# A change to a kernel

A Trainium2 kernel in raw Bass. Each change is traced through the code before it is run; then its result is given, and at the end why.

## The inputs

From the reference program:

~~~python
kernel_name = 'mk_macaron_d1_jaxref_r8_6e67dc'
_drawn_inputs = setup_inputs
def setup_inputs(seed: int=0):
    np.random.seed(seed)
    _w = jnp.asarray
    def _L0_attn_setup():
        import jax, jax.numpy as jnp
        import numpy as np
        import math
        B, S, D_IN, D_KQ, D_OUT = (4, 256, 128, 128, 128)
        key = jax.random.key(seed)
        ks = jax.random.split(key, 7)
        sc = 0.02
        return {'x': jax.random.normal(ks[0], (B, S, D_IN), jnp.float32), 'Wq': jax.random.normal(ks[1], (D_KQ, D_IN), jnp.float32) * sc, 'bq': jax.random.normal(ks[2], (D_KQ,), jnp.float32) * sc, 'Wk': jax.random.normal(ks[3], (D_KQ, D_IN), jnp.float32) * sc, 'bk': jax.random.normal(ks[4], (D_KQ,), jnp.float32) * sc, 'Wv': jax.random.normal(ks[5], (D_OUT, D_IN), jnp.float32) * sc, 'bv': jax.random.normal(ks[6], (D_OUT,), jnp.float32) * sc}
    _L0_attn_in = _L0_attn_setup()
    def _L0_ffn_setup():
        import jax, jax.numpy as jnp
        import numpy as np
        N_HEADS = 4
        key = jax.random.key(seed)
        k1, k2, k3, k4 = jax.random.split(key, 4)
        dmodel, n_experts, expert_size = (128, 64, 128)
        B, S = (4, 256)
        x = jax.random.normal(k1, (B, S, dmodel), dtype=jnp.float32)
        expert_sel = jax.random.normal(k2, (n_experts, dmodel), dtype=jnp.float32) * dmodel ** (-0.5)
        keys = jax.random.normal(k3, (n_experts, dmodel, expert_size), dtype=jnp.float32) * dmodel ** (-0.5)
        values = jax.random.normal(k4, (n_experts, expert_size, dmodel), dtype=jnp.float32) * (n_experts * expert_size) ** (-0.5)
        return {'x': x, 'expert_sel': expert_sel, 'keys': keys, 'values': values}
    _L0_ffn_in = _L0_ffn_setup()
    _d = {'L0_attn_x': _L0_attn_in['x'], 'L0_attn_Wq': _L0_attn_in['Wq'], 'L0_attn_bq': _L0_attn_in['bq'], 'L0_attn_Wk': _L0_attn_in['Wk'], 'L0_attn_bk': _L0_attn_in['bk'], 'L0_attn_Wv': _L0_attn_in['Wv'], 'L0_attn_bv': _L0_attn_in['bv'], 'L0_ffn_expert_sel': _L0_ffn_in['expert_sel'], 'L0_ffn_keys': _L0_ffn_in['keys'], 'L0_ffn_values': _L0_ffn_in['values']}
    _x0 = _d['L0_attn_x']
    _d['L0_attn_x'] = jax.random.normal(jax.random.fold_in(jax.random.key(seed), 1), (4, 1024, 128), dtype=_x0.dtype)
    del _x0
    return _d
def setup_inputs(seed=0):
    import zlib
    import numpy as np
    out = dict(_drawn_inputs(seed))
    spreads = {}
    factors = {'L0_attn_Wq': 8.0, 'L0_attn_bq': 22.081, 'L0_attn_Wk': 8.0, 'L0_attn_bk': 64.0}
    for name, (base, spread) in spreads.items():
        noise = np.random.default_rng([zlib.crc32(name.encode()), seed]).standard_normal(out[name].shape)
        drawn = base * np.exp(spread * noise) if base else spread * noise
        out[name] = jnp.asarray(drawn.astype(out[name].dtype))
    for name, factor in factors.items():
        out[name] = (out[name] * factor).astype(out[name].dtype)
    return out
~~~

## The kernel

This version passes the check below. Parts that the changes do not touch are left out, as marked.

~~~python
import concourse.bass as bass
from concourse import mybir
from contextlib import ExitStack
import math
class SelfSync:
    def __init__(self, eng, sem):
        self.eng, self.sem, self.count, self.loop_part = eng, sem, 0, None
    def did(self, instruction):
        instruction.then_inc(self.sem, 1)
        self.count += 1
    def wait(self):
        self.eng.wait_ge(self.sem, self.count if self.loop_part is None else self.loop_part + self.count)
def moe_attention_macaron_kernel(nc, x, Wq, bq, Wk, bk, Wv, bv, expert_sel, keys, values, out):
    fp32, bf16 = mybir.dt.float32, mybir.dt.bfloat16
    i32, u32 = mybir.dt.int32, mybir.dt.uint32
    ALU, ACT, AX = mybir.AluOpType, mybir.ActivationFunctionType, mybir.AxisListType
    P = 128
    B, S, D = x.shape
    E = keys.shape[0]
    TOP = 4
    NT = B * S // P
    HALVES = 2
    HT = NT // HALVES
    ROUTES = 2 * HALVES
    CH = 4
    RC = HT // CH
    BT = S // P
    BC = BT // CH
    SG = 4
    NG = -(-(HT * TOP + E - 1) // SG)
    SLOTS = NG * SG * P
    UN = 4
    YR = 8
    EPS = 1e-5
    SCALE = 1.0 / math.sqrt(D)
    NEVER = -3.0e38
    LOGIT_CAP = 17.5
    ROUTE_BASE = [0, RC, 2 * RC + 2 * BC, 3 * RC + 4 * BC]
    ATT_BASE = [2 * RC, 3 * RC + 2 * BC]
    x_t = x.rearrange("b (t p) d -> p (b t) d", p=P)
    out_t = out.rearrange("b (t p) d -> p (b t) d", p=P)
    ctx = ExitStack()
    with ctx:
        def sb(name, shape, dt=fp32):
            return ctx.enter_context(nc.sbuf_tensor(name, shape, dt))
        def pb(name, shape, dt=fp32):
            return ctx.enter_context(nc.psum_tensor(name, shape, dt))
        def sem(name):
            return ctx.enter_context(nc.semaphore(name))
        Xs = [nc.dram_tensor(f"sorted_in_{h}", [SLOTS, D], fp32).ap() for h in range(HALVES)]
        Ys = [nc.dram_tensor(f"sorted_out_{h}", [SLOTS, D], fp32).ap() for h in range(HALVES)]
# ... lines 52 to 63 left out
        ident = sb("ident", [P, P])
        ident_b = sb("ident_b", [P, P], bf16)
        later = sb("later", [P, P], bf16)
        before = sb("before", [P, P], bf16)
# ... lines 68 to 76 left out
        eps_c = sb("eps_c", [P, 1])
        w_in = sb("w_in", [P, 4, D])
        wT = sb("wT", [P, 4, P])
        bq_c = sb("bq_c", [P, 1])
        bq_s = sb("bq_s", [P, 1])
# ... lines 82 to 89 left out
        QT = sb("QT", [P, 2, S])
        KT = sb("KT", [P, 2, S])
        V = xin[:, :, :, :].rearrange("p u q d -> p (u q) d").rearrange("p (a b) d -> p a b d", a=2)
        Pm = sb("Pm", [P, 2, S])
        PT = sb("PT", [P, 2, S])
# ... lines 95 to 102 left out
        prod = sb("prod", [P, E, HT])
        pair = prod[:, :, :].rearrange("p e t -> p (e t)").bitcast(bf16).rearrange("p (j e t) -> p j e t", j=2, e=E)
        mask = sb("mask", [P, E, HT], bf16)
        runs = sb("runs", [P, E, HT], bf16)
        slot = sb("slot", [P, HT, 8])
        pos = sb("pos", [P, NT, TOP], u32)
# ... lines 109 to 125 left out
        bank45 = pb("bank45", [P, 2, 512])
        bank67 = pb("bank67", [P, 2, 512])
        x_in = [sem(f"x_in{c}") for c in range(NT // CH)]
        w_loaded = sem("w_loaded")
        keys_loaded = sem("keys_loaded")
        vals_loaded = sem("vals_loaded")
        filled = [sem(f"filled{h}") for h in range(HALVES)]
        zero_ready = sem("zero_ready")
        const_ready = sem("const_ready")
        pool_self = sem("pool_self")
        w_turned = sem("w_turned")
        w_ready = sem("w_ready")
        stats_ready = sem("stats_ready")
        ln_ready = sem("ln_ready")
        rstd_ready = sem("rstd_ready")
        shift_ready = sem("shift_ready")
        normed = sem("normed")
        turned = sem("turned")
        nT_ready = sem("nT_ready")
        chunk_mm = sem("chunk_mm")
# ... lines 146 to 155 left out
        owner_ready = sem("owner_ready")
        rank_mm = sem("rank_mm")
        pos_ready = sem("pos_ready")
# ... lines 159 to 182 left out
        def tile_of(buf, t):
            return buf[:, bass.ds(t, 1), :].rearrange("p o d -> p (o d)")
# ... lines 185 to 197 left out
        def _(sp):
            for c in range(NT // CH):
                sp.dma_start(res[:, c * CH:(c + 1) * CH, :], x_t[:, c * CH:(c + 1) * CH, :]).then_inc(x_in[c], 16)
            sp.wait_ge(zero_ready, 1)
            rows = P * zero.shape[1] // D
            for h in range(HALVES):
                for k in range(SLOTS // rows):
                    sp.dma_start(Xs[h][k * rows:(k + 1) * rows, :].rearrange("(p a) d -> p (a d)", p=P),
                                 zero[:, :]).then_inc(filled[h], 16)
                if h == 0:
                    sp.dma_start(keys_sb[:, :, :], keys.rearrange("k d e -> d k e")).then_inc(keys_loaded, 16)
                    sp.dma_start(vals_sb[:, :, :], values.rearrange("k e v -> e k v")).then_inc(vals_loaded, 16)
            for r in range(ROUTES):
                h = r % HALVES
                n0 = r * NG
                def load(g, n, s):
                    if not isinstance(n, int) or n >= UN:
                        sp.wait_ge(slots_turned, n - (UN - 1))
                    sp.dma_start(xin[:, s, :, :], Xs_g[h][bass.ds(g, 1)].rearrange("o p q d -> (o p) q d")
                                 if not isinstance(g, int) else Xs_g[h][g]).then_inc(xin_loaded[s], 16)
                def store(g, n, s):
                    sp.wait_ge(y_ready, n + 1)
                    sp.dma_start(Ys_g[h][bass.ds(g, 1)].rearrange("o p q d -> (o p) q d")
                                 if not isinstance(g, int) else Ys_g[h][g],
                                 yout[:, s, :, :]).then_inc(y_stored[s], 16)
                sp.wait_ge(scattered[h], 16 * TOP * HT * (r // HALVES + 1))
                if r >= HALVES:
                    sp.wait_ge(combined, HT * (r - HALVES + 1))
                    sp.wait_ge(z_added, 2 * BT * (NT // HT))
                for g in range(UN + 2):
                    load(g, n0 + g, g % UN)
                turns = (NG - UN - 2) // UN
                with sp.Fori(0, turns) as i:
                    for u in range(UN):
                        load(i * UN + (UN + 2 + u), i * UN + (n0 + UN + 2 + u), (2 + u) % UN)
                        store(i * UN + u, i * UN + (n0 + u), u % 2)
                for g in range(turns * UN, NG):
                    if g + UN + 2 < NG:
                        load(g + UN + 2, n0 + g + UN + 2, (g + UN + 2) % UN)
                    store(g, n0 + g, g % 2)
            for c in range(NT // CH):
                sp.wait_ge(combined, NT + (c + 1) * CH)
                sp.dma_start(out_t[:, c * CH:(c + 1) * CH, :], res[:, c * CH:(c + 1) * CH, :]).then_inc(out_stored, 16)
            sp.wait_ge(out_stored, 16 * (NT // CH))
        @block.gpsimd
        def _(gp):
            me = SelfSync(gp, pool_self)
            me.did(nc.gpsimd.memset(ident[:, :], 0.0))
            me.did(nc.gpsimd.memset(ident_b[:, :], 0.0))
            me.did(nc.gpsimd.memset(later[:, :], 0.0))
            me.did(nc.gpsimd.memset(before[:, :], 0.0))
            me.did(nc.gpsimd.memset(upto[:, :], 1.0))
            me.did(nc.gpsimd.memset(restart[:, :, :], 1.0))
            me.wait()
            for buf, op, fill, step, mult, n in (
                    (ident, ALU.not_equal, 1.0, -1, 1, P), (ident_b, ALU.not_equal, 1.0, -1, 1, P),
                    (later, ALU.is_ge, NEVER, -1, 1, P), (before, ALU.is_gt, -1.0, 1, -1, P),
                    (upto, ALU.is_ge, 0.0, 1, -1, E)):
                nc.gpsimd.affine_select(out=buf[:, :], in_=buf[:, :], compare_op=op, fill=fill, base=0,
                                        pattern=[[step, n]], channel_multiplier=mult).then_inc(const_ready, 1)
            nc.gpsimd.memset(restart[:, :, 0:1], 0.0).then_inc(const_ready, 1)
            nc.gpsimd.memset(ones_b[:, :], 1.0).then_inc(const_ready, 1)
            nc.gpsimd.memset(tile_rows[:, :], float(P)).then_inc(const_ready, 1)
            nc.gpsimd.memset(eps_c[:, :], EPS).then_inc(const_ready, 1)
            nc.gpsimd.iota(iota_ei[:, :], pattern=[[1, E]], base=0, channel_multiplier=0).then_inc(const_ready, 1)
            nc.gpsimd.iota(iota_ji[:, :], pattern=[[1, NG * SG]], base=0, channel_multiplier=0).then_inc(const_ready, 1)
            def scatter(r):
                h = r % HALVES
                gp.wait_ge(pos_ready, r + 1)
                if r < HALVES:
                    gp.wait_ge(filled[h], 16 * (SLOTS * D // (P * zero.shape[1])))
                else:
                    gp.wait_ge(slots_turned, NG * (r - HALVES + 1))
                for t in range(h * HT, (h + 1) * HT):
                    for k in range(TOP):
                        nc.gpsimd.indirect_dma_start(
                            out=Xs[h], out_offset=bass.IndirectOffsetOnAxis(ap=pos[:, t, k:k + 1], axis=0),
                            in_=xln[:, t, :], in_offset=None).then_inc(scattered[h], 16)
            def gather(r):
                h = r % HALVES
                for s in range(2):
                    gp.wait_ge(y_stored[s], 16 * (NG // 2) * (r + 1))
                for t in range(HT):
                    m = r * HT + t
                    if m >= 2:
                        gp.wait_ge(gathered[m % 2], 16 * TOP * (m // 2))
                    if m >= YR:
                        gp.wait_ge(combined, m - YR + 1)
                    for k in range(TOP):
                        nc.gpsimd.indirect_dma_start(
                            out=yg[:, m % YR, k, :], out_offset=None, in_=Ys[h],
                            in_offset=bass.IndirectOffsetOnAxis(ap=pos[:, h * HT + t, k:k + 1], axis=0),
                        ).then_inc(gathered[m % 2], 16)
            for f in range(2):
                scatter(2 * f)
                scatter(2 * f + 1)
                gather(2 * f)
                gather(2 * f + 1)
        @block.tensor
        def _(pe):
            pe.wait_ge(const_ready, 11)
            pe.wait_ge(w_loaded, 16 * 7)
            for j in range(4):
                n = P if j < 3 else E
                last = nc.tensor.transpose(bank67[:, 0, j * P:j * P + n], w_in[0:n, j, :], ident[0:n, 0:n])
            last.then_inc(w_turned, 1)
            def turn_chunk(idx, s, tile0):
                pe.wait_ge(normed, idx + 1)
                if idx >= 2:
                    pe.wait_ge(nT_ready, idx - 1)
                for q in range(CH):
                    last = nc.tensor.transpose(bank01[:, s, q * P:(q + 1) * P], xln[:, tile0 + q, :], ident[:, :])
                last.then_inc(turned, 1)
            def route(r):
                h = r % HALVES
                def logits(c):
                    idx = ROUTE_BASE[r] + c
                    pe.wait_ge(nT_ready, idx + 1)
                    if r * RC + c >= 2:
                        pe.wait_ge(logits_out, r * RC + c - 1)
                    for q in range(CH):
                        last = nc.tensor.matmul(bank23[:, c % 2, q * E:(q + 1) * E], nT[:, c % 2, q * P:(q + 1) * P],
                                                wT[:, 3, 0:E], start=True, stop=True)
                    last.then_inc(chunk_mm, 1)
                if r == 0:
                    pe.wait_ge(w_ready, 1)
                if r >= HALVES:
                    pe.wait_ge(z_added, 2 * BT * (r - 1))
                for c in range(RC + 1):
                    if c < RC:
                        t0 = h * HT + c * CH
                        turn_chunk(ROUTE_BASE[r] + c, c % 2, t0)
                    if c >= 1:
                        logits(c - 1)
                pe.wait_ge(runs_ready, r + 1)
                nc.tensor.matmul(bank67[0:E, 0, 0:1], runs[:, :, HT - 1], ones_b[:, 0:1],
                                 start=True, stop=True).then_inc(cnt_mm, 1)
                eh = E // 2
                for j in range(2):
                    nc.tensor.matmul(bank45[:, j, :], before[:, :], mask[:, j * eh:(j + 1) * eh, :].rearrange("p e t -> p (e t)"),
                                     start=True, stop=False)
                    nc.tensor.matmul(bank45[:, j, :], ones_b[:, :], runs[:, j * eh:(j + 1) * eh, :].rearrange("p e t -> p (e t)"),
                                     start=False, stop=False)
                pe.wait_ge(tiles_ready, r + 1)
                nc.tensor.matmul(bank67[0:E, 0, 0:1], upto[:, :], tiles_b[:, :], start=True, stop=True).then_inc(end_mm, 1)
                pe.wait_ge(start_ready, r + 1)
                nc.tensor.matmul(bank67[0:1, 1, 0:NG * SG], ones_b[0:E, 0:1], past[:, :],
                                 start=True, stop=True).then_inc(owner_mm, 1)
                for j in range(2):
                    last = nc.tensor.matmul(bank45[:, j, :].rearrange("p (e t) -> p e t", t=HT), tile_rows[:, :],
                                            start_d[:, j * eh:(j + 1) * eh].unsqueeze(2).to_broadcast([E, eh, HT]),
                                            start=False, stop=True)
                last.then_inc(rank_mm, 1)
            def experts(r):
                h = r % HALVES
                regs = [pe.alloc_register(f"pe_owner{r}_{q}") for q in range(SG)]
                pe.wait_ge(owner_ready, r + 1)
                pe.wait_ge(pos_ready, r + 1)
                if r == 0:
                    pe.wait_ge(vals_loaded, 16)
                def turn(n, s, u):
                    pe.wait_ge(xin_loaded[u], u_count(n, u))
                    if not isinstance(n, int) or n >= 2:
                        pe.wait_ge(sxT_ready, n - 1)
                    for q in range(SG):
                        last = nc.tensor.transpose(bank01[:, s, q * P:(q + 1) * P], xin[:, u, q, :], ident[:, :])
                    last.then_inc(slots_turned, 1)
                def u_count(n, u):
                    return (n - u) * (16 // UN) + 16 if not isinstance(n, int) else 16 * (n // UN + 1)
                def first(n, s):
                    pe.wait_ge(sxT_ready, n + 1)
                    pe.wait_ge(keys_staged, n + 1)
                    if not isinstance(n, int) or n >= 2:
                        pe.wait_ge(h_ready, n - 1)
                    for q in range(SG):
                        last = nc.tensor.matmul(bank23[:, s, q * P:(q + 1) * P], wk[:, s, q, :],
                                                sxT[:, s, q * P:(q + 1) * P], start=True, stop=True)
                    last.then_inc(h_mm, 1)
                def second(n, s, g):
                    pe.load(regs, owner[0:1, h, bass.ds(g * SG, SG)])
                    pe.wait_ge(h_ready, n + 1)
                    if not isinstance(n, int) or n >= 2:
                        pe.wait_ge(y_ready, n - 1)
                    for q in range(SG):
                        e = pe.snap(regs[q], min_val=0, max_val=E - 1)
                        last = nc.tensor.matmul(bank45[:, s, q * D:(q + 1) * D], hT[:, s, q * P:(q + 1) * P],
                                                vals_sb[:, bass.ds(e, 1), :].rearrange("p o d -> p (o d)"),
                                                start=True, stop=True)
                    last.then_inc(y_mm, 1)
                def step(g, n, u):
                    if g is None or g + 2 < NG:
                        turn(n + 2, u % 2, (u + 2) % UN)
                    if g is None or (g >= -1 and g + 1 < NG):
                        first(n + 1, (u + 1) % 2)
                    if g is None or g >= 0:
                        second(n, u % 2, n - r * NG)
                skewed(pe, r, step)
            def attend(pair):
# ... lines 396 to 418 left out
                def scores(j):
# ... lines 420 to 427 left out
                    for c in range(-(-w // 512)):
# ... lines 429 to 432 left out
                        if diag:
                            last = nc.tensor.matmul(score_bank[j % 2][:, c, n - P:n], ident_b[:, :], later[:, :],
                                                    start=False, stop=True)
                    last.then_inc(s_mm, 1)
                def turn_probs(j):
                    z, i = pair * 2 * BT + j, j % BT
                    pe.wait_ge(exp_ready, z + 1)
                    if z >= 1:
                        pe.wait_ge(pT_ready, z)
                    for n in range(i + 1):
                        last = nc.tensor.transpose(bank01[:, n // 4, (n % 4) * P:(n % 4 + 1) * P],
                                                   Pm[:, j % 2, n * P:(n + 1) * P], ident[:, :])
                    last.then_inc(p_turned, 1)
                def weigh(j):
                    z, row, i = pair * 2 * BT + j, j // BT, j % BT
                    pe.wait_ge(pT_ready, z + 1)
                    if z >= 2:
                        pe.wait_ge(z_added, z - 1)
                    for n in range(i + 1):
                        last = nc.tensor.matmul(bank23[:, j % 2, 0:D], PT[:, j % 2, n * P:(n + 1) * P], V[:, row, n, :],
                                                start=(n == 0), stop=(n == i))
                    last.then_inc(z_mm, 1)
                scores(0)
                scores(1)
                turn_probs(0)
                for j in range(2 * BT):
                    if j + 2 < 2 * BT:
                        scores(j + 2)
                    if j + 1 < 2 * BT:
                        turn_probs(j + 1)
                    weigh(j)
            route(0)
            route(1)
            experts(0)
            experts(1)
            attend(0)
            route(2)
            attend(1)
            route(3)
            experts(2)
            experts(3)
        @block.scalar
        def _(act):
            nc.scalar.preload_act_table_set("natural_log_exp_and_others")
            for j, w in enumerate((Wq, Wk, Wv, expert_sel)):
                act.dma_start(w_in[0:w.shape[0], j, :], w).then_inc(w_loaded, 16)
            act.dma_start(bq_c[:, :], bq.rearrange("(p o) -> p o", o=1)).then_inc(w_loaded, 16)
            act.dma_start(bk_c[:, :], bk.rearrange("(p o) -> p o", o=1)).then_inc(w_loaded, 16)
            act.dma_start(bv_r[:, :], bv.rearrange("(o d) -> o d", o=1).to_broadcast([P, D])).then_inc(w_loaded, 16)
            act.wait_ge(w_loaded, 16 * 7)
            nc.scalar.mul(bq_s[:, :], bq_c[:, :], SCALE)
            act.wait_ge(w_turned, 1)
            nc.scalar.copy(wT[:, 0:3, :], bank67[:, 0, 0:3 * P].rearrange("p (j n) -> p j n", j=3))
            nc.scalar.copy(wT[:, 3, 0:E], bank67[:, 0, 3 * P:3 * P + E]).then_inc(w_ready, 1)
            def inverse_spread(idx, c):
                act.wait_ge(stats_ready, idx + 1)
                nc.scalar.activation(lnv[:, c, :], var[:, c, :], ACT.Ln, bias=eps_c[:, 0:1]).then_inc(ln_ready, 1)
                act.wait_ge(ln_ready, idx + 1)
                nc.scalar.activation(rstd[:, c, :], lnv[:, c, :], ACT.Exp, scale=-0.5).then_inc(rstd_ready, 1)
            def normalise(idx, c, tile0):
                act.wait_ge(shift_ready, idx + 1)
                for q in range(CH):
                    last = nc.scalar.activation(xln[:, tile0 + q, :], res[:, tile0 + q, :], ACT.Identity,
                                                bias=shift[:, c, q:q + 1], scale=rstd[:, c, q:q + 1])
                last.then_inc(normed, 1)
            def copy_turned(idx, c):
                act.wait_ge(turned, idx + 1)
                if idx >= 2:
                    act.wait_ge(chunk_mm, idx - 1)
                nc.scalar.copy(nT[:, c, :], bank01[:, c, :]).then_inc(nT_ready, 1)
            def norm_steps(base, chunks, tile0, after=None):
                for c in range(chunks + 2):
                    if c < chunks:
                        inverse_spread(base + c, c % 2)
                    if 0 <= c - 1 < chunks:
                        normalise(base + c - 1, (c - 1) % 2, tile0 + (c - 1) * CH)
                    if 0 <= c - 2:
                        copy_turned(base + c - 2, (c - 2) % 2)
                        if after is not None:
                            after(c - 2)
            def route(r):
                h = r % HALVES
                if r >= HALVES:
                    act.wait_ge(scattered[h], 16 * TOP * HT)
                norm_steps(ROUTE_BASE[r], RC, h * HT)
                act.wait_ge(top_ready, (r + 1) * RC)
                if r >= 1:
                    act.wait_ge(gates_ready, r)
                nc.scalar.activation(ge[:, :, :], top[:, :, 0:TOP], ACT.Exp, scale=-1.0).then_inc(gate_exp, 1)
            def experts(r):
                def step(g, n, u):
                    if g is None or g + 2 < NG:
                        m = n + 2
                        act.wait_ge(slots_turned, m + 1)
                        if not isinstance(m, int) or m >= 2:
                            act.wait_ge(h_mm, m - 1)
                        nc.scalar.copy(sxT[:, u % 2, :], bank01[:, u % 2, :]).then_inc(sxT_ready, 1)
                    if g is None or (g >= -1 and g + 1 < NG):
                        m = n + 1
                        act.wait_ge(h_mm, m + 1)
                        if not isinstance(m, int) or m >= 2:
                            act.wait_ge(y_mm, m - 1)
                        nc.scalar.activation(hT[:, (u + 1) % 2, :], bank23[:, (u + 1) % 2, :], ACT.Relu).then_inc(h_ready, 1)
                skewed(act, r, step)
            def attend(pair):
                score_bank = (bank45, bank67)
                place = ((bank45[:, 0, :], bank45[:, 1, :]), (bank67[:, 1, :], bank23[:, 0, :]))
                def project_out(c):
                    n = 2 * BC * pair + c
                    row, half = c // BC, c % BC
                    to_q, to_k = place[c % 2]
                    act.wait_ge(q_mm, n + 1)
                    nc.scalar.activation(QT[:, row, half * 512:(half + 1) * 512], to_q, ACT.Identity,
                                         bias=bq_s[:, 0:1], scale=SCALE).then_inc(q_ready, 1)
                    act.wait_ge(k_mm, n + 1)
                    nc.scalar.activation(KT[:, row, half * 512:(half + 1) * 512], to_k, ACT.Identity,
                                         bias=bk_c[:, 0:1]).then_inc(k_ready, 1)
                act.wait_ge(scattered[pair], 16 * TOP * HT)
                norm_steps(ATT_BASE[pair], 2 * BC, pair * HT, lambda c: project_out(c - 1) if c else None)
                project_out(2 * BC - 1)
                def exps(j):
                    z, i = pair * 2 * BT + j, j % BT
                    act.wait_ge(max_ready, z + 1)
                    if z >= 2:
                        act.wait_ge(p_turned, z - 1)
                    if z >= 4:
                        act.wait_ge(z_added, z - 3)
                    w = (i + 1) * P
                    nc.scalar.activation(Pm[:, j % 2, 0:w], score_bank[j % 2][:, :, :].rearrange("p a n -> p (a n)")[:, 0:w],
                                         ACT.Exp, bias=nmax[:, j % 2, :], accum_out=rowsum[:, j % 4, :]).then_inc(exp_ready, 1)
                def probs_out(j):
                    z, i = pair * 2 * BT + j, j % BT
                    act.wait_ge(p_turned, z + 1)
                    if z >= 2:
                        act.wait_ge(z_mm, z - 1)
                    if z == 0:
                        act.wait_ge(filled[HALVES - 1], 16 * (SLOTS * D // (P * zero.shape[1])))
                    w = (i + 1) * P
                    nc.scalar.copy(PT[:, j % 2, 0:w], bank01[:, :, :].rearrange("p a n -> p (a n)")[:, 0:w]).then_inc(pT_ready, 1)
                exps(0)
                exps(1)
                probs_out(0)
                for j in range(2 * BT):
                    if j + 1 < 2 * BT:
                        probs_out(j + 1)
                    if j + 2 < 2 * BT:
                        exps(j + 2)
            route(0)
            route(1)
            experts(0)
            experts(1)
            attend(0)
            route(2)
            attend(1)
            route(3)
            experts(2)
            experts(3)
        @block.vector
        def _(dve):
            me = SelfSync(dve, dve_self)
            nc.vector.memset(zero, 0.0).then_inc(zero_ready, 1)
            def spread(idx, c, tile0):
                for q in range(CH):
                    me.did(nc.vector.bn_stats(stats[:, c, q, :], res[:, tile0 + q, :]))
                me.wait()
                even, odd = stats[:, c, :, 1], stats[:, c, :, 4]
                me.did(nc.vector.tensor_tensor(msum[:, c, :], even, odd, ALU.add))
                me.did(nc.vector.tensor_tensor(mdif[:, c, :], even, odd, ALU.subtract))
                me.did(nc.vector.tensor_tensor(dev2[:, c, :], stats[:, c, :, 2], stats[:, c, :, 5], ALU.add))
                me.wait()
                me.did(nc.vector.tensor_scalar(mean[:, c, :], msum[:, c, :], -0.5, None, ALU.mult))
                me.did(nc.vector.scalar_tensor_tensor(mdif2[:, c, :], mdif[:, c, :], 0.25, mdif[:, c, :], ALU.mult, ALU.mult))
                me.wait()
                nc.vector.scalar_tensor_tensor(var[:, c, :], dev2[:, c, :], 1.0 / D, mdif2[:, c, :],
                                               ALU.mult, ALU.add).then_inc(stats_ready, 1)
            def shifts(idx, c):
                dve.wait_ge(rstd_ready, idx + 1)
                nc.vector.tensor_tensor(shift[:, c, :], mean[:, c, :], rstd[:, c, :], ALU.mult).then_inc(shift_ready, 1)
            def route(r, between=lambda: None):
                h = r % HALVES
                def pick(c):
                    dve.wait_ge(chunk_mm, ROUTE_BASE[r] + c + 1)
                    nc.vector.tensor_scalar(lg[:, c * CH:(c + 1) * CH, :], bank23[:, c % 2, 0:CH * E].rearrange("p (q e) -> p q e", e=E),
                                            LOGIT_CAP, -100.0, ALU.min, ALU.max).then_inc(logits_out, 1)
                    dve.wait_ge(logits_out, r * RC + c + 1)
                    for t in range(c * CH, (c + 1) * CH):
                        last = nc.vector.max(top[:, t, :], lg[:, t, :])
                    last.then_inc(top_ready, 1)
                    dve.wait_ge(top_ready, r * RC + c + 1)
                    for t in range(c * CH, (c + 1) * CH):
                        me.did(nc.vector.max_index(topi[:, t, :], top[:, t, :], lg[:, t, :]))
                for s in range(RC + 4):
# ... lines 625 to 635 left out
                    if s >= 4:
                        pick(s - 4)
                        between()
                me.wait()
                me.did(nc.vector.tensor_copy(topb[:, :, :], topi[:, :, 0:TOP].rearrange("p t k -> p k t")))
                me.wait()
                me.did(nc.vector.tensor_tensor(hot, iota_e[:, :, :].unsqueeze(1).to_broadcast([P, TOP, E, HT]),
                                               topb[:, :, :].unsqueeze(2).to_broadcast([P, TOP, E, HT]), ALU.is_equal))
                me.wait()
                me.did(nc.vector.tensor_tensor(pair, hot[:, 0:2, :, :], hot[:, 2:4, :, :], ALU.add))
                me.wait()
                me.did(nc.vector.tensor_tensor(mask[:, :, :], pair[:, 0, :, :], pair[:, 1, :, :], ALU.add))
                me.wait()
                nc.vector.tensor_tensor_scan(runs[:, :, :].rearrange("p e t -> p (e t)"), restart[:, :, :].rearrange("p e t -> p (e t)"),
                                             mask[:, :, :].rearrange("p e t -> p (e t)"), 0.0,
                                             ALU.mult, ALU.add).then_inc(runs_ready, 1)
                dve.wait_ge(cnt_mm, r + 1)
                me.did(nc.vector.tensor_scalar(cnt_i[:, :], bank67[0:E, 0, 0:1], float(P - 1), None, ALU.add))
                me.wait()
                me.did(nc.vector.tensor_scalar(cnt_s[:, :], cnt_i[:, :], P.bit_length() - 1, None, ALU.arith_shift_right))
                me.wait()
                nc.vector.tensor_copy(tiles_b[:, :], cnt_s[:, :]).then_inc(tiles_ready, 1)
                dve.wait_ge(tiles_ready, r + 1)
                dve.wait_ge(end_mm, r + 1)
                me.did(nc.vector.tensor_copy(end_c[:, :], bank67[0:E, 0, 0:1]))
                me.wait()
                me.did(nc.vector.tensor_tensor(start_c[:, :], end_c[:, :], tiles_b[:, :], ALU.subtract))
                me.did(nc.vector.tensor_scalar(past[:, :], iota_j[:, :], end_c[:, 0:1], None, ALU.is_ge))
                me.wait()
                nc.vector.tensor_scalar(start_d[:, :], ident[0:E, 0:E], start_c[:, 0:1], None, ALU.mult).then_inc(start_ready, 1)
                dve.wait_ge(owner_mm, r + 1)
                nc.vector.tensor_scalar(owner[0:1, h, :], bank67[0:1, 1, 0:NG * SG], float(E - 1), None, ALU.min).then_inc(owner_ready, 1)
                dve.wait_ge(rank_mm, r + 1)
                me.did(nc.vector.scalar_tensor_tensor(prod[:, :, :].rearrange("p e t -> p (e t)"),
                                                      bank45[:, :, :].rearrange("p a n -> p (a n)"), 1.0,
                                                      mask[:, :, :].rearrange("p e t -> p (e t)"), ALU.add, ALU.mult))
                me.wait()
                for t in range(HT):
                    me.did(nc.vector.max(slot[:, t, :], prod[:, :, t]))
                me.wait()
                nc.vector.tensor_scalar(pos[:, h * HT:(h + 1) * HT, :], slot[:, :, 0:TOP], 1.0, None,
                                        ALU.subtract).then_inc(pos_ready, 1)
                dve.wait_ge(gate_exp, r + 1)
                me.did(nc.vector.tensor_scalar(ge[:, :, :], ge[:, :, :], 1.0, 2.0, ALU.add, ALU.mult))
                full = [P, HT, TOP, TOP]
                me.did(nc.vector.tensor_tensor(above[:, :, :, :], topi[:, :, 0:TOP].unsqueeze(2).to_broadcast(full),
                                               topi[:, :, 0:TOP].unsqueeze(3).to_broadcast(full), ALU.is_gt))
                me.wait()
                me.did(nc.vector.reciprocal(gk[:, :, :], ge[:, :, :]))
                me.did(nc.vector.tensor_reduce(rank[:, :, :], above[:, :, :, :], AX.X, ALU.add))
                me.wait()
                me.did(nc.vector.tensor_tensor(placed[:, :, :, :], rank[:, :, :].unsqueeze(2).to_broadcast(full),
                                               iota_k[:, :].unsqueeze(1).unsqueeze(3).to_broadcast(full), ALU.is_equal))
                me.wait()
                me.did(nc.vector.tensor_tensor(gsel[:, :, :, :], placed[:, :, :, :], gk[:, :, :].unsqueeze(2).to_broadcast(full),
                                               ALU.mult))
                me.wait()
                nc.vector.tensor_reduce(gate[:, h * HT:(h + 1) * HT, :], gsel[:, :, :, :], AX.X, ALU.add).then_inc(gates_ready, 1)
                dve.wait_ge(gates_ready, r + 1)
            def combine(m, tile, s, ring=None):
                if isinstance(m, int):
                    dve.wait_ge(gathered[s], 16 * TOP * (m // 2 + 1))
                    rows = yg[:, m % YR, :, :]
                else:
                    dve.wait_ge(gathered[s], m * (16 * TOP // 2) + (2 - s) * (16 * TOP // 2))
                    rows = yg[:, bass.ds(ring, 1), :, :].rearrange("p o k d -> p (o k) d")
                for k in range(TOP):
                    ins = nc.vector.scalar_tensor_tensor(
                        tile_of(res, tile), rows[:, k, :], gate[:, bass.ds(tile, 1), k:k + 1].rearrange("p o d -> p (o d)"),
                        tile_of(res, tile), ALU.mult, ALU.add)
                    if k < TOP - 1:
                        me.did(ins)
                        me.wait()
                    else:
                        ins.then_inc(combined, 1)
            def experts(r):
                h = r % HALVES
                regs = [dve.alloc_register(f"dve_owner{r}_{q}") for q in range(SG)]
                dve.wait_ge(owner_ready, r + 1)
                if r == 0:
                    dve.wait_ge(keys_loaded, 16)
                def stage(n, s, g):
                    dve.load(regs, owner[0:1, h, bass.ds(g * SG, SG)])
                    if not isinstance(n, int) or n >= 2:
                        dve.wait_ge(h_mm, n - 1)
                    for q in range(SG):
                        e = dve.snap(regs[q], min_val=0, max_val=E - 1)
                        last = nc.vector.tensor_copy(wk[:, s, q, :], keys_sb[:, bass.ds(e, 1), :].rearrange("p o d -> p (o d)"))
                    last.then_inc(keys_staged, 1)
                def step(g, n, u):
                    if g is None or g + 2 < NG:
                        stage(n + 2, u % 2, n - r * NG + 2)
                    if g is None or g >= 0:
                        dve.wait_ge(y_mm, n + 1)
                        if isinstance(n, int):
                            if n >= 2:
                                dve.wait_ge(y_stored[u % 2], 16 * (n // 2))
                        else:
                            dve.wait_ge(y_stored[u % 2], n * 8 - 8 * (u % 2))
                        nc.vector.tensor_copy(yout[:, u % 2, :, :].rearrange("p q d -> p (q d)"),
                                              bank45[:, u % 2, :]).then_inc(y_ready, 1)
                        if h == 1 and u % 2 == 1:
                            tile_after(g, n, u)
                def tile_after(g, n, u):
                    if g is not None:
                        t = g // 2
                        combine((r - 1) * HT + t, t, t % 2)
                    else:
                        i2 = loop_turn[0]
                        t = i2 * (UN // 2) + u // 2
                        combine(t + (r - 1) * HT, t, (u // 2) % 2, t % YR)
                loop_turn = [None]
                for g in range(-2, UN if r == 0 else 0):
                    step(g, r * NG + g, g)
                first_turn = 1 if r == 0 else 0
                turns = NG // UN - 1 - first_turn
                per_turn = (UN // 2) * (TOP - 1) if h == 1 else 0
                n_before = me.count
                with dve.Fori(first_turn, first_turn + turns) as i:
                    loop_turn[0] = i
                    me.loop_part = i * per_turn if per_turn else None
                    for u in range(UN):
                        step(None, i * UN + (r * NG + u), u)
                me.loop_part = None
                assert me.count - n_before == per_turn
                me.count += per_turn * (turns - 1)
                for g in range(NG - UN, NG):
                    step(g, r * NG + g, g)
            def attend(pair, between):
                dve.wait_ge(combined, (pair + 1) * HT)
                place_v = (bank67[:, 0, :], bank23[:, 1, :])
                def values_out(c):
                    n = 2 * BC * pair + c
                    dve.wait_ge(chunk_mm, ATT_BASE[pair] + c + 1)
                    nc.vector.tensor_tensor(V[:, c // BC, (c % BC) * CH:(c % BC + 1) * CH, :],
                                            place_v[c % 2].rearrange("p (q d) -> p q d", d=D),
                                            bv_r[:, :].unsqueeze(1).to_broadcast([P, CH, D]), ALU.add).then_inc(v_ready, 1)
                for c in range(2 * BC + 2):
                    if c < 2 * BC:
                        spread(ATT_BASE[pair] + c, c % 2, pair * HT + c * CH)
                    if 0 <= c - 1 < 2 * BC:
                        shifts(ATT_BASE[pair] + c - 1, (c - 1) % 2)
                between(-2)
                for c in range(2 * BC):
                    values_out(c)
                between(-1)
                def largest(j):
                    dve.wait_ge(s_mm, pair * 2 * BT + j + 1)
                    src = (bank45, bank67)[j % 2][:, :, :].rearrange("p a n -> p (a n)")
                    nc.vector.tensor_reduce(nmax[:, j % 2, :], src[:, 0:(j % BT + 1) * P], AX.X, ALU.max,
                                            negate=True).then_inc(max_ready, 1)
                largest(0)
                largest(1)
                for j in range(2 * BT):
                    z = pair * 2 * BT + j
                    if j + 2 < 2 * BT:
                        largest(j + 2)
                    if j < 2:
                        dve.wait_ge(exp_ready, z + 1)
                    me.did(nc.vector.reciprocal(rinv[:, j % 2, :], rowsum[:, j % 4, :]))
                    me.wait()
                    dve.wait_ge(z_mm, z + 1)
                    nc.vector.scalar_tensor_tensor(res[:, z, :], bank23[:, j % 2, 0:D], rinv[:, j % 2, :], res[:, z, :],
                                                   ALU.mult, ALU.add).then_inc(z_added, 1)
                    between(j)
                dve.wait_ge(z_added, 2 * BT * (pair + 1))
            done = [0]
            def combine_next(upto_n):
                while done[0] < min(upto_n, HT):
                    m = HT + done[0]
                    combine(m, m, m % 2)
                    done[0] += 1
# ... lines 808 to 820 left out
_INS = ['L0_attn_x', 'L0_attn_Wq', 'L0_attn_bq', 'L0_attn_Wk', 'L0_attn_bk', 'L0_attn_Wv', 'L0_attn_bv',
        'L0_ffn_expert_sel', 'L0_ffn_keys', 'L0_ffn_values']
def kernel(**inputs):
# ... lines 824 to 829 left out
    for name in _INS:
        a = _np.ascontiguousarray(inputs[name])
        arrays[f"in_{name}_dram"] = a
        args.append(nc.dram_tensor(f"in_{name}_dram", a.shape, _mybir.dt.from_np(a.dtype), kind="ExternalInput").ap())
    shape = inputs['L0_attn_x'].shape
    out = nc.dram_tensor("out_0_dram", shape, _mybir.dt.float32, kind="ExternalOutput").ap()
# ... lines 836 to 839 left out
~~~

## The check

Each version is built for the chip and then run in the instruction-level simulator with its race detector on. The run must end, and the outputs must be finite and agree with the reference within bounds. A version can fail by a data race, a semaphore race, a deadlock, NaN or inf, wrong values, a read of memory that it has not written, or a refusal by the build. The simulator fills memory that was never written with NaN and refuses most reads of bytes that still belong to an earlier tile.

## Change 1, to the kernel above

~~~diff
--- before.py
+++ after.py
@@ -31,6 +31,7 @@
     SLOTS = NG * SG * P
     UN = 4
     YR = 8
+    LAG = UN // 2
     EPS = 1e-5
     SCALE = 1.0 / math.sqrt(D)
     NEVER = -3.0e38
@@ -133,6 +134,9 @@
         zero_ready = sem("zero_ready")
         const_ready = sem("const_ready")
         pool_self = sem("pool_self")
+        sel_loaded = sem("sel_loaded")
+        sel_turned = sem("sel_turned")
+        sel_ready = sem("sel_ready")
         w_turned = sem("w_turned")
         w_ready = sem("w_ready")
         stats_ready = sem("stats_ready")
@@ -263,12 +267,13 @@
             nc.gpsimd.iota(iota_ji[:, :], pattern=[[1, NG * SG]], base=0, channel_multiplier=0).then_inc(const_ready, 1)
             def scatter(r):
                 h = r % HALVES
-                gp.wait_ge(pos_ready, r + 1)
                 if r < HALVES:
                     gp.wait_ge(filled[h], 16 * (SLOTS * D // (P * zero.shape[1])))
                 else:
                     gp.wait_ge(slots_turned, NG * (r - HALVES + 1))
                 for t in range(h * HT, (h + 1) * HT):
+                    if t % CH == 0:
+                        gp.wait_ge(pos_ready, r * RC + t % HT // CH + 1)
                     for k in range(TOP):
                         nc.gpsimd.indirect_dma_start(
                             out=Xs[h], out_offset=bass.IndirectOffsetOnAxis(ap=pos[:, t, k:k + 1], axis=0),
@@ -295,12 +300,15 @@
                 gather(2 * f + 1)
         @block.tensor
         def _(pe):
-            pe.wait_ge(const_ready, 11)
-            pe.wait_ge(w_loaded, 16 * 7)
-            for j in range(4):
-                n = P if j < 3 else E
-                last = nc.tensor.transpose(bank67[:, 0, j * P:j * P + n], w_in[0:n, j, :], ident[0:n, 0:n])
-            last.then_inc(w_turned, 1)
+            def turn_sel():
+                pe.wait_ge(sel_loaded, 16)
+                nc.tensor.transpose(bank67[:, 0, 0:E], w_in[0:E, 3, :], ident[0:E, 0:E]).then_inc(sel_turned, 1)
+            def turn_weights():
+                pe.wait_ge(w_loaded, 16 * 6)
+                pe.wait_ge(owner_ready, 1)
+                for j in range(3):
+                    last = nc.tensor.transpose(bank67[:, 0, j * P:(j + 1) * P], w_in[:, j, :], ident[:, :])
+                last.then_inc(w_turned, 1)
             def turn_chunk(idx, s, tile0):
                 pe.wait_ge(normed, idx + 1)
                 if idx >= 2:
@@ -320,15 +328,20 @@
                                                 wT[:, 3, 0:E], start=True, stop=True)
                     last.then_inc(chunk_mm, 1)
                 if r == 0:
-                    pe.wait_ge(w_ready, 1)
+                    pe.wait_ge(const_ready, 11)
                 if r >= HALVES:
                     pe.wait_ge(z_added, 2 * BT * (r - 1))
                 for c in range(RC + 1):
                     if c < RC:
                         t0 = h * HT + c * CH
                         turn_chunk(ROUTE_BASE[r] + c, c % 2, t0)
+                    if r == 0 and c == 0:
+                        turn_sel()
+                        pe.wait_ge(sel_ready, 1)
                     if c >= 1:
                         logits(c - 1)
+                if r == 1:
+                    pe.wait_ge(w_ready, 1)
                 pe.wait_ge(runs_ready, r + 1)
                 nc.tensor.matmul(bank67[0:E, 0, 0:1], runs[:, :, HT - 1], ones_b[:, 0:1],
                                  start=True, stop=True).then_inc(cnt_mm, 1)
@@ -352,7 +365,7 @@
                 h = r % HALVES
                 regs = [pe.alloc_register(f"pe_owner{r}_{q}") for q in range(SG)]
                 pe.wait_ge(owner_ready, r + 1)
-                pe.wait_ge(pos_ready, r + 1)
+                pe.wait_ge(pos_ready, (r + 1) * RC)
                 if r == 0:
                     pe.wait_ge(vals_loaded, 16)
                 def turn(n, s, u):
@@ -462,6 +475,7 @@
                         turn_probs(j + 1)
                     weigh(j)
             route(0)
+            turn_weights()
             route(1)
             experts(0)
             experts(1)
@@ -474,16 +488,21 @@
         @block.scalar
         def _(act):
             nc.scalar.preload_act_table_set("natural_log_exp_and_others")
-            for j, w in enumerate((Wq, Wk, Wv, expert_sel)):
-                act.dma_start(w_in[0:w.shape[0], j, :], w).then_inc(w_loaded, 16)
+            act.dma_start(w_in[0:E, 3, :], expert_sel).then_inc(sel_loaded, 16)
+            for j, w in enumerate((Wq, Wk, Wv)):
+                act.dma_start(w_in[:, j, :], w).then_inc(w_loaded, 16)
             act.dma_start(bq_c[:, :], bq.rearrange("(p o) -> p o", o=1)).then_inc(w_loaded, 16)
             act.dma_start(bk_c[:, :], bk.rearrange("(p o) -> p o", o=1)).then_inc(w_loaded, 16)
             act.dma_start(bv_r[:, :], bv.rearrange("(o d) -> o d", o=1).to_broadcast([P, D])).then_inc(w_loaded, 16)
-            act.wait_ge(w_loaded, 16 * 7)
-            nc.scalar.mul(bq_s[:, :], bq_c[:, :], SCALE)
-            act.wait_ge(w_turned, 1)
-            nc.scalar.copy(wT[:, 0:3, :], bank67[:, 0, 0:3 * P].rearrange("p (j n) -> p j n", j=3))
-            nc.scalar.copy(wT[:, 3, 0:E], bank67[:, 0, 3 * P:3 * P + E]).then_inc(w_ready, 1)
+            act.wait_ge(const_ready, 11)
+            def sel_out():
+                act.wait_ge(sel_turned, 1)
+                nc.scalar.copy(wT[:, 3, 0:E], bank67[:, 0, 0:E]).then_inc(sel_ready, 1)
+            def weights_out():
+                act.wait_ge(w_loaded, 16 * 6)
+                nc.scalar.mul(bq_s[:, :], bq_c[:, :], SCALE)
+                act.wait_ge(w_turned, 1)
+                nc.scalar.copy(wT[:, 0:3, :], bank67[:, 0, 0:3 * P].rearrange("p (j n) -> p j n", j=3)).then_inc(w_ready, 1)
             def inverse_spread(idx, c):
                 act.wait_ge(stats_ready, idx + 1)
                 nc.scalar.activation(lnv[:, c, :], var[:, c, :], ACT.Ln, bias=eps_c[:, 0:1]).then_inc(ln_ready, 1)
@@ -500,12 +519,14 @@
                 if idx >= 2:
                     act.wait_ge(chunk_mm, idx - 1)
                 nc.scalar.copy(nT[:, c, :], bank01[:, c, :]).then_inc(nT_ready, 1)
-            def norm_steps(base, chunks, tile0, after=None):
+            def norm_steps(base, chunks, tile0, after=None, once=None):
                 for c in range(chunks + 2):
                     if c < chunks:
                         inverse_spread(base + c, c % 2)
                     if 0 <= c - 1 < chunks:
                         normalise(base + c - 1, (c - 1) % 2, tile0 + (c - 1) * CH)
+                    if c == 1 and once is not None:
+                        once()
                     if 0 <= c - 2:
                         copy_turned(base + c - 2, (c - 2) % 2)
                         if after is not None:
@@ -514,7 +535,7 @@
                 h = r % HALVES
                 if r >= HALVES:
                     act.wait_ge(scattered[h], 16 * TOP * HT)
-                norm_steps(ROUTE_BASE[r], RC, h * HT)
+                norm_steps(ROUTE_BASE[r], RC, h * HT, once=sel_out if r == 0 else None)
                 act.wait_ge(top_ready, (r + 1) * RC)
                 if r >= 1:
                     act.wait_ge(gates_ready, r)
@@ -578,6 +599,7 @@
                     if j + 2 < 2 * BT:
                         exps(j + 2)
             route(0)
+            weights_out()
             route(1)
             experts(0)
             experts(1)
@@ -666,15 +688,16 @@
                 dve.wait_ge(owner_mm, r + 1)
                 nc.vector.tensor_scalar(owner[0:1, h, :], bank67[0:1, 1, 0:NG * SG], float(E - 1), None, ALU.min).then_inc(owner_ready, 1)
                 dve.wait_ge(rank_mm, r + 1)
-                me.did(nc.vector.scalar_tensor_tensor(prod[:, :, :].rearrange("p e t -> p (e t)"),
-                                                      bank45[:, :, :].rearrange("p a n -> p (a n)"), 1.0,
-                                                      mask[:, :, :].rearrange("p e t -> p (e t)"), ALU.add, ALU.mult))
-                me.wait()
-                for t in range(HT):
-                    me.did(nc.vector.max(slot[:, t, :], prod[:, :, t]))
-                me.wait()
-                nc.vector.tensor_scalar(pos[:, h * HT:(h + 1) * HT, :], slot[:, :, 0:TOP], 1.0, None,
-                                        ALU.subtract).then_inc(pos_ready, 1)
+                for c in range(RC):
+                    ts = slice(c * CH, (c + 1) * CH)
+                    me.did(nc.vector.scalar_tensor_tensor(prod[:, :, ts], bank45[:, :, :].rearrange("p a (e t) -> p (a e) t", t=HT)[:, :, ts],
+                                                          1.0, mask[:, :, ts], ALU.add, ALU.mult))
+                    me.wait()
+                    for t in range(c * CH, (c + 1) * CH):
+                        me.did(nc.vector.max(slot[:, t, :], prod[:, :, t]))
+                    me.wait()
+                    nc.vector.tensor_scalar(pos[:, h * HT + c * CH:h * HT + (c + 1) * CH, :], slot[:, ts, 0:TOP], 1.0, None,
+                                            ALU.subtract).then_inc(pos_ready, 1)
                 dve.wait_ge(gate_exp, r + 1)
                 me.did(nc.vector.tensor_scalar(ge[:, :, :], ge[:, :, :], 1.0, 2.0, ALU.add, ALU.mult))
                 full = [P, HT, TOP, TOP]
@@ -737,23 +760,22 @@
                         if h == 1 and u % 2 == 1:
                             tile_after(g, n, u)
                 def tile_after(g, n, u):
-                    if g is not None:
-                        t = g // 2
+                    if g is None:
+                        t = loop_turn[0] * (UN // 2) + (u // 2 - LAG)
+                        combine(t + (r - 1) * HT, t, (u // 2 - LAG) % 2, t % YR)
+                    elif g // 2 >= LAG:
+                        t = g // 2 - LAG
                         combine((r - 1) * HT + t, t, t % 2)
-                    else:
-                        i2 = loop_turn[0]
-                        t = i2 * (UN // 2) + u // 2
-                        combine(t + (r - 1) * HT, t, (u // 2) % 2, t % YR)
                 loop_turn = [None]
-                for g in range(-2, UN if r == 0 else 0):
+                first_turn = 1 if r == 0 or h == 1 else 0
+                for g in range(-2, first_turn * UN):
                     step(g, r * NG + g, g)
-                first_turn = 1 if r == 0 else 0
                 turns = NG // UN - 1 - first_turn
                 per_turn = (UN // 2) * (TOP - 1) if h == 1 else 0
                 n_before = me.count
                 with dve.Fori(first_turn, first_turn + turns) as i:
                     loop_turn[0] = i
-                    me.loop_part = i * per_turn if per_turn else None
+                    me.loop_part = i * per_turn - first_turn * per_turn if per_turn else None
                     for u in range(UN):
                         step(None, i * UN + (r * NG + u), u)
                 me.loop_part = None
@@ -761,6 +783,9 @@
                 me.count += per_turn * (turns - 1)
                 for g in range(NG - UN, NG):
                     step(g, r * NG + g, g)
+                if h == 1:
+                    for t in range(HT - LAG, HT):
+                        combine((r - 1) * HT + t, t, t % 2)
             def attend(pair, between):
                 dve.wait_ge(combined, (pair + 1) * HT)
                 place_v = (bank67[:, 0, :], bank23[:, 1, :])
~~~

### Trace

1. The hunks in order.
 - `LAG = UN // 2` = 2.
 - New semaphores `sel_loaded`, `sel_turned`, `sel_ready`.
 - `scatter`: the `pos_ready` wait moves into the tile loop, per chunk of CH tiles.
 - PE: the start block becomes `turn_sel` (bank67[:,0,0:64]) and `turn_weights` (bank67[:,0,0:384]). `const_ready` 11 moves into route(0), and `w_ready` is awaited in route(1).
 - PE `experts`: `pos_ready` target becomes `(r + 1) * RC`.
 - ACT: DMA order, `w_loaded` count 6, explicit `const_ready`, `sel_out`, `weights_out`, and `once` in `norm_steps`.
 - DVE `route`: prod, slot and pos in RC chunks, each raising `pos_ready`.
 - DVE `experts`: combines lag by LAG, the loop starts at turn 1 for h == 1, and a tail of combines is added.

2. Constants: NT = 32, HT = 16, RC = 4, BT = 8, BC = 2, NG = ceil(127/4) = 32, ROUTE_BASE = [0, 4, 12, 20].

3. `pos_ready` counting. DVE raises it once per chunk, so route r ends at 4(r+1). Scatter waits `r * RC + t % HT // CH + 1`: r=0, t=0 gives 1; r=1, t=16 gives 5; r=3, t=28 gives 12+3+1 = 16. The last wait of each route equals 4(r+1), and PE waits that same total. Only DVE raises the semaphore on the printed lines, so value v means chunk v−1 is written.

4. Can the scatter read `pos` while DVE writes it? Chunk c of DVE writes `pos[:, h*HT + c*CH : h*HT + (c+1)*CH, :]`. The scatter of chunk c reads exactly those tiles after the wait, and later DVE writes hit other tiles. Old gathers are the other readers. Route(2) overwrites tiles 0–15, and attend(0) first waits `combined` ≥ 16, which follows the gathers of m = 0..15. Route(3) follows attend(1)'s wait of 32. The fill or `slots_turned` wait still precedes the first scatter DMA.

5. Chunked prod. `"p a (e t) -> p (a e) t"` with t=16 gives e=32; the stride of a is 512 = 32*16, so (a e) merges to 64 at step 16. The slice is [P,64,4], matching `prod[:, :, ts]` and `mask[:, :, ts]`. The operand has one PSUM input and one SBUF input; the Trainium skill on PSUM allows VectorE at most one PSUM tensor input, which holds. `max` reads `prod[:, :, t]` after `me.wait()`, and `pos` reads `slot` after another. The bytes of successive chunks are disjoint. `pair` shares prod's bytes, but mask was built from it and awaited before.

6. Does PE overwrite bank45 early? In route(1) the first bank45 matmul follows `runs_ready` ≥ 2, which DVE raises after all four awaited chunk reads of route(0). In experts(0), `second` needs `h_ready`, then `first`, then `keys_staged`, plus `pos_ready` ≥ 4. That covers route(0) only; route(1)'s read is covered if DVE stages after route(1). The DVE top-level order is left out and not changed by the diff; each chunk's read is awaited before its `pos`, so the last read still precedes everything after the route.

7. `sel` path. The ACT queue loads `expert_sel`, raising `sel_loaded` to 16, the full count. PE in route(0) waits `const_ready` 11, turns chunk 0 (needs `normed` 1), then `turn_sel`, then waits `sel_ready`. ACT at c=0 does inverse_spread(0); at c=1 inverse_spread(1), normalise(0), then `sel_out`. Is there a cycle? PE needs `normed` 1, which is issued before `sel_out`; ACT needs `sel_turned`, which PE issues before its `sel_ready` wait. ACT's copy_turned(0) and normalise(1) come after and feed turn_chunk(1) and logits(0). No cycle. wT[:,3] is first read in logits(0), after `sel_ready`.

8. Constants for ACT. `eps_c` was formerly covered through `w_turned`; `act.wait_ge(const_ready, 11)` now covers it. The GpSimd increments number 5 + 6 = 11. DVE's use of `ident` and `restart` follows `chunk_mm`, after PE's wait of 11.

9. bank67 between sel and weights. The cnt matmul follows `sel_ready`, so ACT's read is over. `turn_weights` overwrites bank67[:,0] after `owner_ready` ≥ 1; DVE's reads of cnt and `end_c` are awaited before, and the owner read itself raises the semaphore. No PSUM collision with DVE follows there, since DVE's remaining route(0) read is of bank45. ACT reads after `w_turned`. PE's next bank67 write in route(1) follows `pe.wait_ge(w_ready, 1)`, and DVE's next bank67 read follows `cnt_mm` 2.

10. Does `weights_out` stall the ring? ACT reaches it after raising `gate_exp` 1. PE's `turn_weights` needs DVE's `owner_ready` 1, which in route(0) precedes the `gate_exp` wait and needs only PE and ACT work already issued. PE then enters route(1), needing `normed` from ACT's route(1), after `weights_out`; ACT needs only `w_turned`, already issued by PE. No cycle.

11. Biases. `w_loaded` collects six DMAs, and both waits ask for 96, the full total. `bq_s` and `bk_c` are used by ACT after that wait. `bv_r` on DVE follows `chunk_mm` in attend, issued by PE after its wait of 96. `wT[:, 0:3]` is first used in attend, after `w_ready`.

12. Lagged combines, r=1. Prefix g = −2..3: g=1 and g=3 give g//2 = 0 and 1, below LAG, so none. Loop turns = 8−1−1 = 6, i = 1..6: u=1 gives t = 2i−2, u=3 gives 2i−1. First trip 0, 1; i=3 gives 4, 5; last 10, 11. Then g=29 gives 12, g=31 gives 13, and the tail 14, 15. All sixteen come once, in order, so `combined` stays equal to m+1.

13. Dynamic indices. s is (0−2)%2 = 0 for even t and (1−2)%2 = 1 for odd t. The wait `m*32 + (2−s)*32`: m=0 gives 64; m=1 gives 64; m=11 gives 384 = 64*6. Ring t%8 equals m%8 for r=1 and for r=3, since 32 is a multiple of 8. t is never negative because i begins at 1.

14. SelfSync. per_turn = 6. `loop_part = i*6 − 6` is 0 on trip 1, 30 on trip 6. The prefix adds no `did`, so the waits match the real count. The assert sees 6, and `count += 6*5` gives 36 in all.

15. Prefix for r=1 now static: n=32 waits `y_stored[0]` ≥ 256, n=33 waits `y_stored[1]` ≥ 256; the dynamic form gave 32*8 = 256 and 33*8−8 = 256. The stage indices g+2 = 0..5 continue into the loop at 6.

16. Does the lag starve the gathers? gather(0) at m=8 waits `combined` 1, made on trip 1; the combine of t=0 needs gathered m=0, which needs only r=0's stores. DVE steps between do not await later gathers. The tail needs m=15, whose gather waits `combined` 8, already made. gather(1) waits for r=1 stores, needing every r=1 step but no later gather. attend(0) waits `combined` 16, reached by the tail.

17. Forecast: no fault follows from the traced lines. The riskiest new access is `turn_weights` overwriting bank67 in mid-route, closed by `pe.wait_ge(owner_ready, 1)` and by `pe.wait_ge(w_ready, 1)`. The remaining doubt is in the omitted DVE order and alias lines. A pass is expected.

Verdict before the run: it passes the check (chance of passing: 86 in 100).

### Result

The version passed the check.

## Why change 1 passed

A near version failed with a data race:

~~~text
RaceCondition: Single-core race (core 0)
READ(eps_c) without proper synchronization with prior op WRITE(eps_c) which is Pool instruction #20, but this READ is only synchronized with Pool instructions through #4.
Prior Instruction I-577 :  PL Memset out=[dt.float32@eps_c_set:[[1, 128], [1, 1]]] mode=Const constant=925353388  update:S[const_ready]++1
Current Instruction I-5291 : ACT Activation wait:S[stats_ready]>=1 out=[dt.float32@lnv_set:[[8, 128], [1, 4]]] in=[dt.float32@var_set:[[8, 128], [1, 4]], dt.float32@eps_c_set:[[1, 128], [1, 1]], 1, 0] func=ActivationFunctionType.Ln  update:S[ln_ready]++1
~~~

From that version to this one:

~~~diff
--- before.py
+++ after.py
@@ -495,4 +495,5 @@
             act.dma_start(bk_c[:, :], bk.rearrange("(p o) -> p o", o=1)).then_inc(w_loaded, 16)
             act.dma_start(bv_r[:, :], bv.rearrange("(o d) -> o d", o=1).to_broadcast([P, D])).then_inc(w_loaded, 16)
+            act.wait_ge(const_ready, 11)
             def sel_out():
                 act.wait_ge(sel_turned, 1)
~~~

The easiest place to break was ACT's first read of `eps_c` in `inverse_spread`. Before the change, ACT reached it only after `act.wait_ge(w_turned, 1)`, and PE raised `w_turned` after its own `pe.wait_ge(const_ready, 11)`, so the Pool memset of `eps_c` was ordered through PE. The change moves `w_turned` into `weights_out`, after route(0), so that chain no longer precedes the `Ln`. `act.wait_ge(const_ready, 11)` replaces it: the five `affine_select`, four memsets and two `iota` make 11 increments, so 11 covers every one of them.

The near version differs only by that line. Its message names the pair: the Pool Memset of `eps_c` (`update:S[const_ready]++1`), and the ACT Activation with `func=ActivationFunctionType.Ln` whose only shown wait is `S[stats_ready]>=1`. ACT was synchronized with Pool only through #4, the write being #20. DVE's `zero` and `bn_stats` work, behind `stats_ready`, does not order that memset.

The deciding rule is in the message, and the Trainium skill agrees: engines run in parallel and synchronize only through semaphores. An unordered read could take unwritten bytes on a chip too; not run there.

The trace in hindsight. The forecast was right. Step 8 decided it: "`eps_c` was formerly covered through `w_turned`; `act.wait_ge(const_ready, 11)` now covers it", with 5 + 6 = 11 recounted correctly. Step 17 ranked bank67 as the riskiest new access instead, though its two waits do hold.

Step 9 holds: DVE's route(0) reads of bank67, for cnt, `end_c` and `owner`, are all finished once `owner_ready` is 1, so `turn_weights` writes after them.

Step 6 leaned on the omitted DVE top-level order, and step 16 on the omitted `skewed` for the other engines; the pass settles those doubts for the simulator only.

To carry over. When a change moves or removes a wait on one engine, list every buffer whose first reads, on that engine or on others, relied on that wait, and find the direct or chained wait that now orders each one.
